# LayerNorm prologue of the attention block: finer-grained loads and statistics, six PSUM banks for the x transposes, and reordered first-group work on the tensor, vector and pool engines

A Trainium2 kernel in raw Bass, reviewed for correctness before it was run.

## The reference

~~~python
import numpy as np
import jax
import jax.numpy as jnp
def _softmax(x, axis=-1):
    return jax.nn.softmax(x, axis=axis)
def _gelu(x):
    return jax.nn.gelu(x, approximate=True)
def _silu(x):
    return jax.nn.silu(x)
def _sigmoid(x):
    return jax.nn.sigmoid(x)
def _layernorm(x, axis=-1, eps=1e-05):
    m = jnp.mean(x, axis=axis, keepdims=True)
    v = jnp.var(x, axis=axis, keepdims=True)
    return (x - m) / jnp.sqrt(v + eps)
def _scatter_add(tgt, idx, src, axis=0):
    return tgt.at[idx].add(src)
def _segment_sum(src, seg, n):
    return jax.ops.segment_sum(src, seg, n)
kernel_name = 'mk_recurrent_d1_jaxref_r8_622ddb'
def setup_inputs(seed: int=0):
    np.random.seed(seed)
    _w = jnp.asarray
    def _L0_attn_setup():
        import jax, jax.numpy as jnp
        import numpy as np
        import math
        B, S, DM = (1, 256, 512)
        H, HKV, HD = (32, 8, 128)
        EPS = 1e-06
        NEG_INF = -1e+30
        def _alibi_slopes(n_heads: int) -> np.ndarray:
            start = 2 ** (-2 ** (-(math.log2(n_heads) - 3)))
            return np.array([start * start ** i for i in range(n_heads)], dtype=np.float32)
        def _rmsnorm(t, w):
            tf = t.astype(jnp.float32)
            inv = jax.lax.rsqrt(jnp.mean(tf * tf, axis=-1, keepdims=True) + EPS)
            return (tf * inv * w).astype(t.dtype)
        key = jax.random.key(seed)
        ks = jax.random.split(key, 5)
        std = 0.02
        return {'x': jax.random.normal(ks[0], (B, S, DM), dtype=jnp.float32), 'Wq': jax.random.normal(ks[1], (H * HD, DM), dtype=jnp.float32) * std, 'Wk': jax.random.normal(ks[2], (HKV * HD, DM), dtype=jnp.float32) * std, 'Wv': jax.random.normal(ks[3], (HKV * HD, DM), dtype=jnp.float32) * std, 'Wo': jax.random.normal(ks[4], (H * HD, DM), dtype=jnp.float32).T * (std / math.sqrt(2 * 32)), 'q_norm_w': jnp.ones((HD,), dtype=jnp.float32), 'k_norm_w': jnp.ones((HD,), dtype=jnp.float32)}
    _L0_attn_in = _L0_attn_setup()
    def _L0_ffn_setup():
        import jax, jax.numpy as jnp
        import numpy as np
        GROUP_SIZE = 128
        def dequantize(imatrix, scales, zeros, group_size, out_dtype):
            rs = jnp.repeat(scales, group_size, axis=0)
            rz = jnp.repeat(zeros, group_size, axis=0)
            return ((imatrix.astype(rs.dtype) - rz.astype(rs.dtype)) * rs).astype(out_dtype)
        key = jax.random.key(seed)
        ks = jax.random.split(key, 10)
        H, I, G = (512, 1792, GROUP_SIZE)
        B, S = (4, 256)
        x = jax.random.normal(ks[0], (B, S, H), dtype=jnp.float32)
        gate_w = jax.random.randint(ks[1], (H, I), 0, 16, dtype=jnp.int32)
        gate_z = jax.random.randint(ks[2], (H // G, I), 0, 16, dtype=jnp.int32)
        gate_s = jax.random.uniform(ks[3], (H // G, I), dtype=jnp.float32) * 0.01
        up_w = jax.random.randint(ks[4], (H, I), 0, 16, dtype=jnp.int32)
        up_z = jax.random.randint(ks[5], (H // G, I), 0, 16, dtype=jnp.int32)
        up_s = jax.random.uniform(ks[6], (H // G, I), dtype=jnp.float32) * 0.01
        down_w = jax.random.randint(ks[7], (I, H), 0, 16, dtype=jnp.int32)
        down_z = jax.random.randint(ks[8], (I // G, H), 0, 16, dtype=jnp.int32)
        down_s = jax.random.uniform(ks[9], (I // G, H), dtype=jnp.float32) * 0.01
        return {'x': x, 'gate_w': gate_w, 'gate_z': gate_z, 'gate_s': gate_s, 'up_w': up_w, 'up_z': up_z, 'up_s': up_s, 'down_w': down_w, 'down_z': down_z, 'down_s': down_s}
    _L0_ffn_in = _L0_ffn_setup()
    _d = {'L0_attn_x': _L0_attn_in['x'], 'L0_attn_Wq': _L0_attn_in['Wq'], 'L0_attn_Wk': _L0_attn_in['Wk'], 'L0_attn_Wv': _L0_attn_in['Wv'], 'L0_attn_Wo': _L0_attn_in['Wo'], 'L0_attn_q_norm_w': _L0_attn_in['q_norm_w'], 'L0_attn_k_norm_w': _L0_attn_in['k_norm_w'], 'L0_ffn_gate_w': _L0_ffn_in['gate_w'], 'L0_ffn_gate_z': _L0_ffn_in['gate_z'], 'L0_ffn_gate_s': _L0_ffn_in['gate_s'], 'L0_ffn_up_w': _L0_ffn_in['up_w'], 'L0_ffn_up_z': _L0_ffn_in['up_z'], 'L0_ffn_up_s': _L0_ffn_in['up_s'], 'L0_ffn_down_w': _L0_ffn_in['down_w'], 'L0_ffn_down_z': _L0_ffn_in['down_z'], 'L0_ffn_down_s': _L0_ffn_in['down_s']}
    _x0 = _d['L0_attn_x']
    _d['L0_attn_x'] = jax.random.normal(jax.random.fold_in(jax.random.key(seed), 1), (1, 1024, 512), dtype=_x0.dtype)
    del _x0
    return _d
def reference(L0_attn_x, L0_attn_Wq, L0_attn_Wk, L0_attn_Wv, L0_attn_Wo, L0_attn_q_norm_w, L0_attn_k_norm_w, L0_ffn_gate_w, L0_ffn_gate_z, L0_ffn_gate_s, L0_ffn_up_w, L0_ffn_up_z, L0_ffn_up_s, L0_ffn_down_w, L0_ffn_down_z, L0_ffn_down_s):
    def _L0_attn_ref(x, Wq, Wk, Wv, Wo, q_norm_w, k_norm_w):
        import jax, jax.numpy as jnp
        import numpy as np
        import math
        B, S, DM = (1, 256, 512)
        H, HKV, HD = (32, 8, 128)
        EPS = 1e-06
        NEG_INF = -1e+30
        def _alibi_slopes(n_heads: int) -> np.ndarray:
            start = 2 ** (-2 ** (-(math.log2(n_heads) - 3)))
            return np.array([start * start ** i for i in range(n_heads)], dtype=np.float32)
        def _rmsnorm(t, w):
            tf = t.astype(jnp.float32)
            inv = jax.lax.rsqrt(jnp.mean(tf * tf, axis=-1, keepdims=True) + EPS)
            return (tf * inv * w).astype(t.dtype)
        b, s, _ = x.shape
        G = H // HKV
        q = (x @ Wq.T).reshape(b, s, H, HD).transpose(0, 2, 1, 3)
        k = (x @ Wk.T).reshape(b, s, HKV, HD).transpose(0, 2, 1, 3)
        v = (x @ Wv.T).reshape(b, s, HKV, HD).transpose(0, 2, 1, 3)
        q = _rmsnorm(q, q_norm_w)
        k = _rmsnorm(k, k_norm_w)
        qg = q.reshape(b, HKV, G, s, HD)
        scores = jnp.einsum('bkgqd,bksd->bkgqs', qg, k) / math.sqrt(HD)
        slopes = jnp.asarray(_alibi_slopes(H)).reshape(HKV, G)
        pos = jnp.arange(s, dtype=jnp.float32)
        rel = pos[None, :] - pos[:, None]
        bias = jnp.where(rel > 0, NEG_INF, slopes[:, :, None, None] * rel)
        attn = jax.nn.softmax(scores + bias[None], axis=-1)
        out = jnp.einsum('bkgqs,bksd->bkgqd', attn, v)
        out = out.reshape(b, H, s, HD).transpose(0, 2, 1, 3).reshape(b, s, H * HD)
        return out @ Wo.T
    def _L0_ffn_ref(x, gate_w, gate_z, gate_s, up_w, up_z, up_s, down_w, down_z, down_s):
        import jax, jax.numpy as jnp
        import numpy as np
        GROUP_SIZE = 128
        def dequantize(imatrix, scales, zeros, group_size, out_dtype):
            rs = jnp.repeat(scales, group_size, axis=0)
            rz = jnp.repeat(zeros, group_size, axis=0)
            return ((imatrix.astype(rs.dtype) - rz.astype(rs.dtype)) * rs).astype(out_dtype)
        dt = x.dtype
        gate_proj = dequantize(gate_w, gate_s, gate_z, GROUP_SIZE, dt)
        up_proj = dequantize(up_w, up_s, up_z, GROUP_SIZE, dt)
        down_proj = dequantize(down_w, down_s, down_z, GROUP_SIZE, dt)
        gate = jax.nn.silu(jnp.dot(x, gate_proj))
        up = jnp.dot(x, up_proj)
        return jnp.dot(gate * up, down_proj)
    x = L0_attn_x
    xn = _layernorm(x, axis=-1)
    s = _L0_attn_ref(xn, L0_attn_Wq, L0_attn_Wk, L0_attn_Wv, L0_attn_Wo, L0_attn_q_norm_w, L0_attn_k_norm_w)
    g = _silu(_L0_ffn_ref(xn, L0_ffn_gate_w, L0_ffn_gate_z, L0_ffn_gate_s, L0_ffn_up_w, L0_ffn_up_z, L0_ffn_up_s, L0_ffn_down_w, L0_ffn_down_z, L0_ffn_down_s))
    x = x + s * g
    return x
_drawn_inputs = setup_inputs
def setup_inputs(seed=0):
    import zlib
    import numpy as np
    out = dict(_drawn_inputs(seed))
    spreads = {'L0_attn_q_norm_w': (1.0, 0.6), 'L0_attn_k_norm_w': (1.0, 0.6)}
    factors = {'L0_attn_Wq': 8.0,
     'L0_attn_Wk': 8.0,
     'L0_attn_Wv': 5.924,
     'L0_attn_Wo': 5.873,
     'L0_ffn_gate_s': 8.0,
     'L0_ffn_up_s': 8.0,
     'L0_ffn_down_s': 8.0}
    for name, (base, spread) in spreads.items():
        noise = np.random.default_rng([zlib.crc32(name.encode()), seed]).standard_normal(out[name].shape)
        drawn = base * np.exp(spread * noise) if base else spread * noise
        out[name] = jnp.asarray(drawn.astype(out[name].dtype))
    for name, factor in factors.items():
        out[name] = (out[name] * factor).astype(out[name].dtype)
    return out
~~~

## The kernel before

This version passed the check below.

Parts that the change does not touch are left out, as marked.

~~~python
from contextlib import ExitStack
import numpy as np
import concourse.bass as bass
from concourse import mybir
F32 = mybir.dt.float32
F32R = mybir.dt.float32r
I32 = mybir.dt.int32
ALU = mybir.AluOpType
ACT = mybir.ActivationFunctionType
P = 128
TOK, DM = 1024, 512
HEADS, GROUPS, HD = 32, 8, 128
PER = HEADS // GROUPS
HID = 1792
QT = TOK // P
KT = DM // P
IT = HID // P
CH = 512
NC = TOK // CH
CT = CH // P
LN_EPS, RMS_EPS = 1e-5, 1e-6
MASKED = -1e30
TILES = list(range(QT - 1, -1, -1))
BASE = [P if t == 4 else 0 for t in range(QT)]
CUTS = [[(0, 256)], [(0, 256)], [(0, 384)], [(0, 512)], [(0, 384), (384, 256)], [(0, 512), (512, 256)],
        [(0, 512), (512, 384)], [(0, 512), (512, 512)]]
PBUF = [(0, 1024), (1024, 896), (1920, 768), (2688, 640)]
PBUF_COLS = 3328
STEP = 384
DIAG = [2048 + 1664, 2048]
PT_COLS = 2048 + 1664 + 4 * STEP + STEP
# ... lines 32 to 39 left out
PARTS = [(t, n) for t in TILES for n in range(len(parts(t)))]
LN_PARTS = QT
def part_no(h, t, n):
    return LN_PARTS + len(PARTS) * h + PARTS.index((t, n))
PRO = ["kv0", "kv1", "kv2", "kv3", "qc1_0", "ssc1_0"]
# ... lines 45 to 54 left out
FIRST, STEADY, LAST = group_order(True, False), group_order(False, False), group_order(False, True)
EPI = ["v0_0"] + [f"w{n}" for n in range(8)]
def split_by_act(name):
    return name[0] in "vq"
class Places:
    def __init__(self, kind, g=None):
        self.order = {"pro": PRO, "first": FIRST, "steady": STEADY, "last": LAST, "epi": EPI}[kind]
        hi = lambda names: sum(map(split_by_act, names))
# ... lines 63 to 87 left out
def attention(nc, stack, keep, x, wq, wkv, wo, slopes, qkw):
    sb = lambda n, shape, dt=F32: stack.enter_context(nc.sbuf_tensor(n, shape, dt))
    sem = lambda n: stack.enter_context(nc.semaphore(n))
# ... lines 91 to 105 left out
    rel = sb("rel", [P, TOK])
    junk = sb("junk", [P, HD])
    ident = sb("ident", [P, P])
    ones = sb("ones", [P, QT])
    sl = sb("sl", [P, HEADS])
    qk_w = sb("qk_w", [P, 2])
    qk = sb("qk", [P, 1])
    cst = sb("cst", [P, 3])
    stats = sb("stats", [P, QT, 6])
    mv = sb("mv", [P, QT, 2])
    var_e = sb("var_e", [P, QT])
    rstd = sb("rstd", [P, QT])
    kss, kms, kinv = sb("kss", [P, QT]), sb("kms", [P, QT]), sb("kinv", [P, QT])
    ms, root, inv, ninv, coef = (sb(n, [P, QT]) for n in ("ms", "root", "inv", "ninv", "coef"))
    low, rsum, rinv = sb("low", [P, QT]), sb("rsum", [P, QT]), sb("rinv", [P, QT])
    S = [stack.enter_context(nc.psum_tensor(f"S{n}", [P, 2 * CH], F32)) for n in range(2)]
    T = [stack.enter_context(nc.psum_tensor(f"T{n}", [P, CH], F32)) for n in range(2)]
    O = [stack.enter_context(nc.psum_tensor(f"O{n}", [P, CH], F32)) for n in range(2)]
    x_in, tab_in = sem("x_in"), sem("tab_in")
    wq_ld, wkv_ld, wo_ld = sem("wq_ld"), sem("wkv_ld"), sem("wo_ld")
    wq_split, wkv_split, wo_split = sem("wq_split"), sem("wkv_split"), sem("wo_split")
    setup, ln, ln_var, ln_rstd, xn_ready = sem("setup"), sem("ln"), sem("ln_var"), sem("ln_rstd"), sem("xn_ready")
    sT_zero, qk_ready = sem("sT_zero"), sem("qk_ready")
    tr_ready, tr_hi, tr_lo = sem("tr_ready"), sem("tr_hi"), sem("tr_lo")
    out_ready, out_hi, out_free = sem("out_ready"), sem("out_hi"), sem("out_free")
    kss_ready, kms_ready, kinv_ready, kn_ready, v_ready = (
        sem("kss_ready"), sem("kms_ready"), sem("kinv_ready"), sem("kn_ready"), sem("v_ready"))
    kt_ready, kt_hi, kt_lo = sem("kt_ready"), sem("kt_hi"), sem("kt_lo")
    root_ready, coef_ready = sem("root_ready"), sem("coef_ready")
    bias_ready, scores_ready, logits_ready = sem("bias_ready"), sem("scores_ready"), sem("logits_ready")
    exps_ready, rinv_ready, probs_ready = sem("exps_ready"), sem("rinv_ready"), sem("probs_ready")
    wq_hi, wkv_hi, wo_hi, v_hi_done = sem("wq_hi"), sem("wkv_hi"), sem("wo_hi"), sem("v_hi_done")
    SETUP = 7
    def pbuf(idx, t):
        a, w = PBUF[idx % 4]
        return pb[:, a:a + (t + 1) * P]
    def pt_lot(pt, t, n):
        k0, m = parts(t)[n]
        c, ql = t // CT, t % CT
        if k0 == 0 and c == 1:
            return pt[:, 0:4 * CH].rearrange("p (k w) -> p k w", w=CH)[:, :, ql * P:(ql + 1) * P]
        a = DIAG[c] + ql * P
        return pt[:, a:a + m * STEP].rearrange("p (k w) -> p k w", w=STEP)[:, :, 0:P]
    block = stack.enter_context(nc.Block())
    @block.sync
    def _(sp):
        for i in range(QT):
            sp.dma_start(xs[:, i, :], x[i]).then_inc(x_in, 16)
        sp.dma_start(wkv_in[:, :, :], wkv[0]).then_inc(wkv_ld, 16)
        sp.dma_start(wq_in[:, :, :], wq[0]).then_inc(wq_ld, 16)
        sp.dma_start(sl[:, :], slopes).then_inc(tab_in, 16)
        sp.dma_start(qk_w[:, :], qkw).then_inc(tab_in, 16)
        sp.dma_start(wo_in[:, :], wo[0]).then_inc(wo_ld, 16)
        def group(g, last=False):
            for j in range(PER):
                h = g * PER + j
                if j == 0 and not last:
                    sp.wait_ge(wkv_split, g + 1)
                    sp.dma_start(wkv_in[:, :, :], wkv[g + 1]).then_inc(wkv_ld, 16)
                if not (last and j == PER - 1):
                    sp.wait_ge(wq_split, h + 1)
                    sp.dma_start(wq_in[:, :, :], wq[h + 1]).then_inc(wq_ld, 16)
                    sp.wait_ge(wo_split, h + 1)
                    sp.dma_start(wo_in[:, :], wo[h + 1]).then_inc(wo_ld, 16)
        group(0)
        with sp.Fori(1, GROUPS - 1) as g:
            group(g)
        group(GROUPS - 1, last=True)
    @block.gpsimd
    def _(pool):
        g_ = nc.gpsimd
        g_.memset(ones[:, :], 1.0).then_inc(setup, 1)
        g_.memset(cst[:, 0:1], -0.5).then_inc(setup, 1)
        g_.memset(cst[:, 1:2], 0.5).then_inc(setup, 1)
        g_.memset(cst[:, 2:3], -1.0).then_inc(setup, 1)
        g_.memset(ident[:, :], 0.0).then_inc(setup, 1)
        g_.iota(rel[:, :], pattern=[[1, TOK]], base=-(TOK - P), channel_multiplier=-1,
                allow_small_or_imprecise_dtypes=True).then_inc(setup, 1)
        pool.wait_ge(setup, 6)
        g_.affine_select(out=ident[:, :], in_=ident[:, :], compare_op=ALU.not_equal, fill=1.0, base=0,
                         pattern=[[-1, P]], channel_multiplier=1).then_inc(setup, 1)
        g_.affine_select(out=rel[:, :], in_=rel[:, :], compare_op=ALU.is_ge, fill=MASKED, base=TOK - P,
                         pattern=[[-1, TOK]], channel_multiplier=1).then_inc(setup, 1)
        for c in range(NC):
            a, _, _ = pt_range(c, CT * c + 3)
            for pt in (pt_h, pt_l):
                g_.memset(f(pt[:, a:a + P]), 0.0).then_inc(setup, 1)
        def lo_part(lo, src, hi, hi_done, done, n):
            pool.wait_ge(hi_done, n + 1)
            g_.tensor_tensor(lo, src, f(hi), ALU.subtract).then_inc(done, 1)
        def wq_lo(h):
            lo_part(wq_l[:, :, :], wq_in[:, :, :], wq_h[:, :, :], wq_hi, wq_split, h)
        def wkv_lo(g):
            lo_part(wkv_l[:, :, :], wkv_in[:, :, :], wkv_h[:, :, :], wkv_hi, wkv_split, g)
        def wo_lo(h, j):
            lo_part(wo_l[:, j, :], wo_in[:, :], wo_h[:, j, :], wo_hi, wo_split, h)
        def norms(h, c, value):
            cs = slice(c * CT, (c + 1) * CT)
            n = h * 2 + (1 - c)
            pool.wait_ge(out_free, value)
            half = lambda k: cst[:, k:k + 1].to_broadcast([P, CT])
            g_.tensor_tensor(root[:, cs], ms[:, cs], half(1), ALU.pow).then_inc(root_ready, 1)
            g_.tensor_tensor(inv[:, cs], ms[:, cs], half(0), ALU.pow).then_inc(root_ready, 1)
            pool.wait_ge(root_ready, n * 2 + 2)
            g_.tensor_tensor(ninv[:, cs], inv[:, cs], half(2), ALU.mult).then_inc(coef_ready, 1)
            slope = sl[:, bass.ds(h, 1)] if not isinstance(h, int) else sl[:, h:h + 1]
            g_.tensor_tensor(coef[:, cs], root[:, cs], slope.to_broadcast([P, CT]),
                             ALU.mult).then_inc(coef_ready, 1)
        def bias(h, idx):
            t = TILES[idx]
            c = t // CT
            pool.wait_ge(coef_ready, h * 4 + (2 - c) * 2)
            if idx < 4:
                if not (isinstance(h, int) and h == 0):
                    prev = TILES[idx + 4]
                    pool.wait_ge(tr_ready, part_no(h - 1, prev, len(parts(prev)) - 1) + 1)
            else:
                prev = TILES[idx - 4]
                pool.wait_ge(tr_ready, part_no(h, prev, len(parts(prev)) - 1) + 1)
            w = (t + 1) * P
            g_.tensor_tensor(pbuf(idx, t), rel[:, TOK - w:TOK], coef[:, t:t + 1].to_broadcast([P, w]),
                             ALU.mult).then_inc(bias_ready, 1)
        def k_norm(g):
            pool.wait_ge(kms_ready, g + 1)
            g_.tensor_tensor(kinv[:, :], kms[:, :], cst[:, 0:1].to_broadcast([P, QT]),
                             ALU.pow).then_inc(kinv_ready, 1)
            pool.wait_ge(kinv_ready, g + 1)
            g_.tensor_tensor(kv[:, :, 0:HD], kv[:, :, 0:HD],
                             kinv[:, :].rearrange("p (k o) -> p k o", o=1).to_broadcast([P, QT, HD]),
                             ALU.mult).then_inc(kn_ready, 1)
        pool.wait_ge(setup, SETUP + 5)
        pool.wait_ge(ln_var, 1)
        g_.tensor_tensor(rstd[:, :], var_e[:, :], cst[:, 0:1].to_broadcast([P, QT]), ALU.pow).then_inc(ln_rstd, 1)
        wkv_lo(0)
        wq_lo(0)
        pool.wait_ge(tr_ready, LN_PARTS)
        g_.memset(s_acc[:, :], 0.0).then_inc(sT_zero, 1)
        pool.wait_ge(tab_in, 32)
        norms(0, 1, Places("pro").n("ssc1_0"))
        bias(0, 0)
        bias(0, 1)
        k_norm(0)
        def group(g, kind):
            at = Places(kind, g)
            last = kind == "last"
            for j in range(PER):
                h = g * PER + j
                more = not (last and j == PER - 1)
                bias(h, 2)
                bias(h, 3)
                if j == 0 and not last:
                    wkv_lo(g + 1)
                wo_lo(h, j)
                if more:
                    wq_lo(h + 1)
                norms(h, 0, at.n(f"ssc0_{j}"))
                if j == 0:
                    lo_part(v_l[:, :, :], kv[:, :, HD:2 * HD], v_h[:, :, :], v_hi_done, v_ready, g)
                bias(h, 4)
                bias(h, 5)
# ... lines 266 to 279 left out
    def _(act):
        a_ = nc.scalar
        def lot(h, t, n):
            no = part_no(h, t, n)
            m = parts(t)[n][1]
            act.wait_ge(tr_ready, no + 1)
            bank = T[PARTS.index((t, n)) % 2]
            a_.activation(pt_lot(pt_h, t, n), bank[:, 0:m * P].rearrange("p (k w) -> p k w", w=P),
                          ACT.Copy).then_inc(tr_hi, 1)
        def lots(h, t):
            for n in range(len(parts(t))):
                lot(h, t, n)
# ... lines 292 to 296 left out
        def q_hi(at, name):
            cs = slice(CH * (name[2] == "1"), CH * (name[2] == "1") + CH)
            act.wait_ge(out_ready, at.n(name))
            a_.activation(q_h[:, cs], O[at.bank(name)][:, :], ACT.Copy)
            a_.activation(sq[:, cs], O[at.bank(name)][:, :], ACT.Square).then_inc(out_hi, 1)
        def v_hi(at, name, j):
            cs = slice(CH * (name[1] == "1"), CH * (name[1] == "1") + CH)
            act.wait_ge(out_ready, at.n(name))
            a_.activation(oT_h[:, j, cs], O[at.bank(name)][:, :], ACT.Copy).then_inc(out_hi, 1)
        def k_squares(at, names, g):
            for name in names:
                act.wait_ge(out_free, at.n(name))
                for k in (2 * int(name[2]), 2 * int(name[2]) + 1):
                    if not (isinstance(g, int) and g * QT + k == 0):
                        act.wait_ge(kss_ready, g * QT + k)
                    a_.activation(junk[:, :], kv[:, k, 0:HD], ACT.Square,
                                  accum_out=kss[:, k:k + 1]).then_inc(kss_ready, 1)
        def wq_hi_part(h):
            act.wait_ge(wq_ld, h * 16 + 16)
            a_.activation(wq_h[:, :, :], wq_in[:, :, :], ACT.Copy).then_inc(wq_hi, 1)
        def wkv_hi_part(g):
            act.wait_ge(wkv_ld, g * 16 + 16)
            a_.activation(wkv_h[:, :, :], wkv_in[:, :, :], ACT.Copy).then_inc(wkv_hi, 1)
        def wo_hi_part(h, j):
            act.wait_ge(wo_ld, h * 16 + 16)
            a_.activation(wo_h[:, j, :], wo_in[:, :], ACT.Copy).then_inc(wo_hi, 1)
        wkv_hi_part(0)
        wq_hi_part(0)
        for i in range(QT):
            act.wait_ge(tr_ready, i + 1)
            a_.activation(xh[:, :, i * P:(i + 1) * P], T[i % 2][:, :].rearrange("p (k w) -> p k w", w=P),
                          ACT.Copy).then_inc(tr_hi, 1)
        pro = Places("pro")
        k_squares(pro, ["kv0", "kv1", "kv2", "kv3"], 0)
        q_hi(pro, "qc1_0")
        def group(g, kind):
            at = Places(kind, g)
            act.wait_ge(qk_ready, 1)
            act.wait_ge(kt_ready, g + 1)
            a_.activation(kT_h[:, :], S[0][:, :], ACT.Copy, scale=qk[:, 0:1]).then_inc(kt_hi, 1)
            for j in range(PER):
                h = g * PER + j
                more = not (kind == "last" and j == PER - 1)
                prev = not (kind == "first" and j == 0)
                if prev:
                    lots(h - 1, 1)
                    lots(h - 1, 0)
                if j > 0:
                    exp(h, 0)
# ... lines 346 to 353 left out
                if j == 0:
                    a_.activation(v_h[:, :, :], kv[:, :, HD:2 * HD], ACT.Copy).then_inc(v_hi_done, 1)
                lots(h, 7)
                wo_hi_part(h, j)
# ... lines 358 to 369 left out
                exp(h, 5)
                exp(h, 6)
                lots(h, 3)
                if kind != "last":
                    k_squares(at, [f"kv{j}"], g + 1)
                lots(h, 2)
                v_hi(at, f"v1_{j}", j)
                exp(h, 7)
        group(0, "first")
        with act.Fori(1, GROUPS - 1) as g:
            group(g, "steady")
        group(GROUPS - 1, "last")
        lots(HEADS - 1, 1)
        lots(HEADS - 1, 0)
        v_hi(Places("epi"), "v0_0", PER - 1)
    @block.vector
    def _(dve):
        v_ = nc.vector
        for i in range(QT):
            dve.wait_ge(x_in, 16 * QT)
            v_.bn_stats(stats[:, i, :], xs[:, i, :]).then_inc(ln, 1)
        for i in range(QT):
            dve.wait_ge(ln, i + 1)
            v_.bn_aggr(mv[:, i, :], stats[:, i, :]).then_inc(ln, 1)
        dve.wait_ge(ln, 2 * QT)
        v_.tensor_scalar(var_e[:, :], mv[:, :, 1], LN_EPS, None, ALU.add).then_inc(ln_var, 1)
        dve.wait_ge(ln_rstd, 1)
        for i in range(QT):
            v_.tensor_scalar(xs[:, i, :], xs[:, i, :], mv[:, i, 0:1], rstd[:, i:i + 1], ALU.subtract,
                             ALU.mult).then_inc(xn_ready, 1)
        dve.wait_ge(tab_in, 32)
        v_.tensor_tensor(qk[:, :], qk_w[:, 0:1], qk_w[:, 1:2], ALU.mult).then_inc(qk_ready, 1)
        for i in range(QT):
            dve.wait_ge(tr_hi, i + 1)
            cs = slice(i * P, (i + 1) * P)
            v_.tensor_tensor(xl[:, :, cs], T[i % 2][:, :].rearrange("p (k w) -> p k w", w=P), f(xh[:, :, cs]),
                             ALU.subtract).then_inc(tr_lo, 1)
        def lot(h, t, n):
            m = parts(t)[n][1]
            dve.wait_ge(tr_hi, part_no(h, t, n) + 1)
            bank = T[PARTS.index((t, n)) % 2]
            v_.tensor_tensor(pt_lot(pt_l, t, n), bank[:, 0:m * P].rearrange("p (k w) -> p k w", w=P),
                             f(pt_lot(pt_h, t, n)), ALU.subtract).then_inc(tr_lo, 1)
        def lots(h, t):
            for n in range(len(parts(t))):
                lot(h, t, n)
        def logits(h, idx):
            t = TILES[idx]
            n = h * QT + (idx + 1)
            dve.compute_val(n)
            dve.wait_ge(setup, SETUP + 5)
            dve.wait_ge(bias_ready, n)
            dve.wait_ge(scores_ready, n)
            v_.tensor_tensor_reduce(out=pbuf(idx, t), in0=S[idx % 2][:, BASE[t]:BASE[t] + (t + 1) * P],
                                    in1=pbuf(idx, t), scale=ninv[:, t:t + 1], scalar=3e38, op0=ALU.add,
                                    op1=ALU.min, accum_out=low[:, idx:idx + 1]).then_inc(logits_ready, 1)
        def normalise(h, idx):
            dve.wait_ge(exps_ready, h * QT + (idx + 1))
            v_.reciprocal(rinv[:, idx:idx + 1], rsum[:, idx:idx + 1]).then_inc(rinv_ready, 1)
            t = TILES[idx]
            dve.wait_ge(rinv_ready, h * QT + (idx + 1))
            v_.tensor_scalar(pbuf(idx, t), pbuf(idx, t), rinv[:, idx:idx + 1], None, ALU.mult
                             ).then_inc(probs_ready, 1)
        def q_lo(at, name):
            cs = slice(CH * (name[2] == "1"), CH * (name[2] == "1") + CH)
            dve.wait_ge(out_hi, at.hi(name))
            v_.tensor_tensor(q_l[:, cs], O[at.bank(name)][:, :], f(q_h[:, cs]), ALU.subtract).then_inc(out_free, 1)
        def v_lo(at, name, j):
            cs = slice(CH * (name[1] == "1"), CH * (name[1] == "1") + CH)
            dve.wait_ge(out_hi, at.hi(name))
            v_.tensor_tensor(oT_l[:, j, cs], O[at.bank(name)][:, :], f(oT_h[:, j, cs]),
                             ALU.subtract).then_inc(out_free, 1)
        def mean_sq(at, name):
            cs = slice(CT * (name[3] == "1"), CT * (name[3] == "1") + CT)
            dve.wait_ge(out_ready, at.n(name))
            v_.tensor_scalar(ms[:, cs], O[at.bank(name)][:, 0:CT], HD * RMS_EPS, None,
                             ALU.add).then_inc(out_free, 1)
        def kv_copy(at, names, g):
            for name in names:
                k = 2 * int(name[2])
                dve.wait_ge(v_ready, g)
                dve.wait_ge(out_ready, at.n(name))
                v_.tensor_copy(kv[:, k:k + 2, :], O[at.bank(name)][:, :].rearrange("p (k w) -> p k w", w=2 * HD)
                               ).then_inc(out_free, 1)
        def k_mean_sq(g):
            dve.wait_ge(kss_ready, g * QT + QT)
            v_.tensor_scalar(kms[:, :], kss[:, :], 1.0 / HD, RMS_EPS, ALU.mult, ALU.add).then_inc(kms_ready, 1)
        def project(at, name, unit):
            m, c = divmod(unit, NC)
            dst = sT[:, m, c * CH:(c + 1) * CH]
            dve.wait_ge(out_ready, at.n(name))
            v_.tensor_tensor(dst, O[at.bank(name)][:, :], dst, ALU.add).then_inc(out_free, 1)
        pro = Places("pro")
        for n in range(4):
            dve.wait_ge(out_ready, pro.n(f"kv{n}"))
            v_.tensor_copy(kv[:, 2 * n:2 * n + 2, :], O[pro.bank(f"kv{n}")][:, :].rearrange("p (k w) -> p k w", w=2 * HD)
                           ).then_inc(out_free, 1)
        q_lo(pro, "qc1_0")
        mean_sq(pro, "ssc1_0")
        k_mean_sq(0)
        dve.wait_ge(sT_zero, 1)
        def group(g, kind):
            at = Places(kind, g)
            last = kind == "last"
            if kind != "first":
                normalise(g * PER - 1, 7)
            dve.wait_ge(kt_hi, g + 1)
            v_.scalar_tensor_tensor(out=kT_l[:, :], in0=S[0][:, :], scalar=qk[:, 0:1], in1=f(kT_h[:, :]),
                                    op0=ALU.mult, op1=ALU.subtract).then_inc(kt_lo, 1)
            for j in range(PER):
                h = g * PER + j
                nx = (j + 1) % PER
                more = not (last and j == PER - 1)
                prev = not (kind == "first" and j == 0)
                w = not (kind == "first" and j < 2)
                unit = 4 * (j % 2)
                if prev and j > 0:
                    normalise(h - 1, 7)
# ... lines 488 to 554 left out
    def _(pe):
        mm = nc.tensor.matmul
        def products(out, terms, between=None, done=0):
            n = 0
            for ah, al, bh, bl in terms:
# ... lines 560 to 565 left out
        def take(at, name):
            first2 = at.order is PRO and at.order.index(name) < 2
            if not first2:
                pe.wait_ge(out_free, at.n(name, more=-1))
            return O[at.bank(name)]
        def lot(h, t, n):
            idx = TILES.index(t)
            k0, m = parts(t)[n]
            no = part_no(h, t, n)
            pe.wait_ge(probs_ready, h * QT + (idx + 1))
            pe.wait_ge(tr_lo, no - 1)
            bank = T[PARTS.index((t, n)) % 2]
            for k in range(m):
                ins = nc.tensor.transpose(bank[:, k * P:(k + 1) * P],
                                          pbuf(idx, t)[:, (k0 + k) * P:(k0 + k + 1) * P], ident[:, :])
            ins.then_inc(tr_ready, 1)
        def lots(h, t):
            for n in range(len(parts(t))):
                lot(h, t, n)
        def scores(h, idx):
            t = TILES[idx]
            if not (isinstance(h, int) and h == 0 and idx < 2):
                pe.wait_ge(logits_ready, h * QT + (idx - 1))
            bank = S[idx % 2]
            qs = slice(t * P, (t + 1) * P)
            cuts = CUTS[t]
            for q, last in ((q_h, False), (q_l, True)):
                for k0, w in cuts:
# ... lines 594 to 597 left out
                    else:
                        ins = mm(out, q[:, qs], kT_h[:, k0:k0 + w], start=False, stop=True)
            ins.then_inc(scores_ready, 1)
        def values(at, name, h, wait, between=None):
            c = int(name[1])
            out = take(at, name)
            last_t = c * CT
            pe.wait_ge(tr_lo, part_no(h, last_t, len(parts(last_t)) - 1) + 1)
            if wait is not None:
                pe.wait_ge(v_ready, wait)
            n = CT * (c + 1)
            for kt in range(n):
                a, w, q0 = pt_range(c, kt)
                o = out[:, q0:q0 + w]
                for i, (v, pt) in enumerate(((v_h, pt_h), (v_h, pt_l), (v_l, pt_h))):
                    ins = mm(o, v[:, kt, :], pt[:, a:a + w], start=(kt + i == 0), stop=(kt == n - 1 and i == 2))
                    for work in (between or {}).get(3 * kt + i + 1, ()):
                        work()
            ins.then_inc(out_ready, 1)
        def q_proj(at, name, h, between=None):
            c = int(name[2])
            out = take(at, name)
            pe.wait_ge(wq_split, h + 1)
            cs = slice(c * CH, (c + 1) * CH)
            products(out[:, :], [(wq_h[:, k, :], wq_l[:, k, :], xh[:, k, cs], xl[:, k, cs]) for k in range(KT)],
                     between).then_inc(out_ready, 1)
        def sums(at, name, of, i):
            c = int(name[3])
            if i == 0:
                take(at, name)
                pe.wait_ge(out_hi, at.hi(of))
            a = (c * CT + i) * P
            ins = mm(O[at.bank(name)][:, i:i + 1], sq[:, a:a + P], ones[:, 0:1], start=True, stop=True)
            if i == CT - 1:
                ins.then_inc(out_ready, 1)
        def sums_between(at, name, of, after):
            return {n: [lambda i=i: sums(at, name, of, i)] for i, n in enumerate(after)}
        def kv_proj(at, name, g, between=None):
            out = take(at, name)
            pe.wait_ge(wkv_split, g + 1)
            for i in range(2):
                a = (2 * int(name[2]) + i) * P
                ins = products(out[:, i * 2 * HD:(i + 1) * 2 * HD],
                               [(xh[:, k, a:a + P], xl[:, k, a:a + P], wkv_h[:, k, :], wkv_l[:, k, :])
                                for k in range(KT)], between, i * 3 * KT)
            ins.then_inc(out_ready, 1)
        def k_transposes(g):
            pe.wait_ge(kn_ready, g + 1)
            if not (isinstance(g, int) and g == 0):
                pe.wait_ge(logits_ready, g * (PER * QT) - 1)
            for k in range(QT):
                ins = nc.tensor.transpose(S[0][:, k * P:(k + 1) * P], kv[:, k, 0:HD], ident[:, :])
            ins.then_inc(kt_ready, 1)
        def project(at, name, unit, h0, v0):
            m, c = divmod(unit, NC)
            j0 = 0 if v0 == "v0_2" else 2
            out = take(at, name)
            pe.wait_ge(wo_split, h0 + 2)
            pe.wait_ge(out_free, at.n(v0))
            ms_, cs = slice(m * P, (m + 1) * P), slice(c * CH, (c + 1) * CH)
            products(out[:, :], [(wo_h[:, j, ms_], wo_l[:, j, ms_], oT_h[:, j, cs], oT_l[:, j, cs])
                                 for j in (j0, j0 + 1)]).then_inc(out_ready, 1)
        pe.wait_ge(setup, SETUP + 5)
        for i in range(QT):
            pe.wait_ge(xn_ready, i + 1)
            if i >= 2:
                pe.wait_ge(tr_lo, i - 1)
            for k in range(KT):
                ins = nc.tensor.transpose(T[i % 2][:, k * P:(k + 1) * P], xs[:, i, k * P:(k + 1) * P], ident[:, :])
            ins.then_inc(tr_ready, 1)
        pro = Places("pro")
        pe.wait_ge(tr_lo, LN_PARTS)
        for n in range(4):
            kv_proj(pro, f"kv{n}", 0)
        q_proj(pro, "qc1_0", 0)
        for i in range(CT):
            sums(pro, "ssc1_0", "qc1_0", i)
        def group(g, kind):
            at = Places(kind, g)
            last = kind == "last"
            k_transposes(g)
            for j in range(PER):
                h = g * PER + j
                nx = (j + 1) % PER
                more = not (last and j == PER - 1)
                prev = not (kind == "first" and j == 0)
                def w_unit(n, h=h, j=j):
                    if kind == "first" and j < 2:
                        return
                    project(at, f"w{n}_{j}", 4 * (j % 2) + n, h - 2 - j % 2, f"v0_{j - j % 2}")
                if j > 0:
                    scores(h, 0)
                if prev:
                    lots(h - 1, 1)
                q_proj(at, f"qc0_{j}", h, {6: [lambda h=h: lots(h - 1, 0)]} if prev else None)
                if j == 0:
                    pe.wait_ge(kt_lo, g + 1)
                    scores(h, 0)
                scores(h, 1)
                if prev:
                    values(at, f"v0_{j}", h - 1, None, sums_between(at, f"ssc0_{j}", f"qc0_{j}", (9, 10, 11, 12)))
                else:
                    for i in range(CT):
                        sums(at, f"ssc0_{j}", f"qc0_{j}", i)
                lots(h, 7)
                scores(h, 2)
                w_unit(0)
                lot(h, 6, 0)
                w_unit(1)
                lot(h, 6, 1)
                scores(h, 3)
                lot(h, 5, 0)
                if more:
# ... lines 711 to 738 left out
def ffn(nc, stack, keep, xT, mats, down_sc, outT):
    sb = lambda n, shape, dt=F32: stack.enter_context(nc.sbuf_tensor(n, shape, dt))
    sem = lambda n: stack.enter_context(nc.semaphore(n))
# ... lines 742 to 745 left out
    KIND = ("gate", "up", "down")
# ... lines 747 to 757 left out
    gate_ps = [stack.enter_context(nc.psum_tensor(f"gate_ps{c}", [P, CH], F32)) for c in range(NC)]
    up_ps = [stack.enter_context(nc.psum_tensor(f"up_ps{c}", [P, CH], F32)) for c in range(NC)]
    y_ps = [stack.enter_context(nc.psum_tensor(f"y_ps{n}", [P, CH], F32)) for n in range(4)]
    UNITS = KT * NC
# ... lines 762 to 771 left out
    LOADS = {"gate": 3, "up": 3, "down": 2}
    @block.sync
    def _(sp):
        def load(k, i, first=False):
            if not first:
                sp.wait_ge(w_ready[k], i)
            sp.dma_start(w_in[k][:, :], mats[k][0][i]).then_inc(ld[k], 16)
            sp.dma_start(z_in[k][:, :], mats[k][1][i].to_broadcast([P, CH])).then_inc(ld[k], 16)
            if k != "down":
                sp.dma_start(s_in[k][:, :], mats[k][2][i].to_broadcast([P, CH])).then_inc(ld[k], 16)
        for k in KIND:
            load(k, 0, first=True)
        sp.dma_start(dsc[:, :, :], down_sc).then_inc(dsc_in, 16)
        sp.dma_start(xt[:, :, :], xT).then_inc(xt_in, 16)
        with sp.Fori(1, IT) as i:
            for k in KIND:
                load(k, i)
        for u in range(UNITS):
            m, c = divmod(u, NC)
            sp.wait_ge(fin_ready, u + 1)
            sp.dma_start(outT[:, m, c * CH:(c + 1) * CH], xt[:, m, c * CH:(c + 1) * CH]).then_inc(stored, 16)
        sp.wait_ge(stored, 16 * UNITS)
    @block.gpsimd
    def _(pool):
        g_ = nc.gpsimd
        g_.memset(yT[:, :, :], 0.0).then_inc(y_zero, 1)
        def scale(k, i):
            pool.wait_ge(w_diff[k], i + 1)
            g_.tensor_tensor(w_f[k][:, :], w_f[k][:, :], s_in[k][:, :], ALU.mult).then_inc(w_scaled[k], 1)
        def weights(k, i, b):
            pool.wait_ge(w_hi[k], i + 1)
            g_.tensor_tensor(w_l[k][b][:, :], w_f[k][:, :], f(w_h[k][b][:, :]), ALU.subtract
                             ).then_inc(w_ready[k], 1)
        def hidden_lo(i, c, b):
            cs = slice(c * CH, (c + 1) * CH)
            pool.wait_ge(h_hi, i * NC + (c + 1))
            g_.tensor_tensor(h_l[b][:, cs], hid[c][:, :], f(h_h[b][:, cs]), ALU.subtract).then_inc(h_lo, 1)
        def step(i, b, last=False):
            if not last:
# ... lines 811 to 831 left out
    def _(act):
        a_ = nc.scalar
        def weights(k, i, b, wait=None):
            act.wait_ge(w_diff[k] if k == "down" else w_scaled[k], i + 1)
            if wait is not None:
                act.wait_ge(*wait)
            a_.activation(w_h[k][b][:, :], w_f[k][:, :], ACT.Copy).then_inc(w_hi[k], 1)
        def step(i, b, first=False, last=False):
            for c in range(NC):
                cs = slice(c * CH, (c + 1) * CH)
                act.wait_ge(gate_ready, i * NC + (c + 1))
                if not first:
                    act.wait_ge(hid_ready, i * NC + (c - 1))
                a_.activation(sg[c][:, :], gate_ps[c][:, :], ACT.Silu).then_inc(sg_ready, 1)
                act.wait_ge(hid_ready, i * NC + (c + 1))
                if not (first):
                    act.wait_ge(y_ready, (i - 1) * UNITS)
                a_.activation(h_h[b][:, cs], hid[c][:, :], ACT.Copy).then_inc(h_hi, 1)
                if last:
                    continue
# ... lines 852 to 865 left out
        for u in range(UNITS):
            m, c = divmod(u, NC)
            cs = slice(c * CH, (c + 1) * CH)
            act.wait_ge(y_added, UNITS * (IT - 1) + u + 1)
            a_.activation(yT[:, m, cs], yT[:, m, cs], ACT.Silu).then_inc(silu_ready, 1)
    @block.vector
    def _(dve):
# ... lines 873 to 875 left out
        def hidden(i, c, first=False):
            dve.wait_ge(sg_ready, i * NC + (c + 1))
            dve.wait_ge(up_ready, i * NC + (c + 1))
            if not first:
                dve.wait_ge(h_lo, i * NC + (c - 1))
            v_.tensor_tensor(hid[c][:, :], sg[c][:, :], up_ps[c][:, :], ALU.mult).then_inc(hid_ready, 1)
        def add(i, units):
            for u in units:
                m, c = divmod(u, NC)
# ... lines 885 to 889 left out
                v_.scalar_tensor_tensor(out=dst, in0=y_ps[u % 4][:, :], scalar=sc, in1=dst, op0=ALU.mult,
                                        op1=ALU.add).then_inc(y_added, 1)
        def diff(i, kinds):
            for k in kinds:
                dve.wait_ge(ld[k], i * (16 * LOADS[k]) + 16 * LOADS[k])
                if not (isinstance(i, int) and i == 0):
                    dve.wait_ge(w_ready[k], i)
                v_.tensor_tensor(w_f[k][:, :], w_in[k][:, :], z_in[k][:, :], ALU.subtract).then_inc(w_diff[k], 1)
        def step(i, first=False, last=False):
            hidden(i, 0, first)
# ... lines 900 to 918 left out
        for u in range(UNITS):
            m, c = divmod(u, NC)
            cs = slice(c * CH, (c + 1) * CH)
            dve.wait_ge(silu_ready, u + 1)
            v_.tensor_tensor(yT[:, m, cs], yT[:, m, cs], sT[:, m, cs], ALU.mult).then_inc(prod_ready, 1)
            dve.wait_ge(prod_ready, u + 1)
            v_.tensor_tensor(xt[:, m, cs], xt[:, m, cs], yT[:, m, cs], ALU.add).then_inc(fin_ready, 1)
# ... lines 926 to 967 left out
def program(nc, x, xT, wq, wkv, wo, slopes, qkw, gate, up, down, down_sc, outT):
    with ExitStack() as keep_stack:
        keep = {
            "xh": keep_stack.enter_context(nc.sbuf_tensor("xh", [P, KT, TOK], F32R)),
            "xl": keep_stack.enter_context(nc.sbuf_tensor("xl", [P, KT, TOK], F32R)),
            "s": keep_stack.enter_context(nc.sbuf_tensor("s_acc", [P, KT * TOK], F32)),
# ... lines 974 to 981 left out
def kernel(**inputs):
# ... lines 983 to 1007 left out
    d = {n: nc.dram_tensor(f"in_{n}", v.shape, mybir.dt.from_np(v.dtype), kind="ExternalInput").ap()
         for n, v in arrays.items()}
    outT = nc.dram_tensor("outT", (P, KT, TOK), F32, kind="ExternalOutput").ap()
# ... lines 1011 to 1017 left out
~~~

## The change

The change shortens the start-up of the attention phase. Each x tile gets its own load semaphore, and the LayerNorm statistics and rstd are computed in two halves, so normalising starts before all of x has arrived. The transposes of normalised x rotate through six PSUM banks (both T banks and the four halves of S, idle at that point) instead of two. Each K/V projection waits only for the two token tiles it reads, and K normalisation and the first `qc0_0` projection move earlier in their engines' streams.

~~~diff
--- before.py
+++ after.py
@@ -120,12 +120,15 @@
     low, rsum, rinv = sb("low", [P, QT]), sb("rsum", [P, QT]), sb("rinv", [P, QT])
     S = [stack.enter_context(nc.psum_tensor(f"S{n}", [P, 2 * CH], F32)) for n in range(2)]
     T = [stack.enter_context(nc.psum_tensor(f"T{n}", [P, CH], F32)) for n in range(2)]
     O = [stack.enter_context(nc.psum_tensor(f"O{n}", [P, CH], F32)) for n in range(2)]
-    x_in, tab_in = sem("x_in"), sem("tab_in")
+    LN_BANKS = [T[0][:, :], T[1][:, :]] + [S[n // 2][:, n % 2 * CH:(n % 2 + 1) * CH] for n in range(4)]
+    x_in = [sem(f"x_in{i}") for i in range(QT)]
+    tab_in = sem("tab_in")
     wq_ld, wkv_ld, wo_ld = sem("wq_ld"), sem("wkv_ld"), sem("wo_ld")
     wq_split, wkv_split, wo_split = sem("wq_split"), sem("wkv_split"), sem("wo_split")
-    setup, ln, ln_var, ln_rstd, xn_ready = sem("setup"), sem("ln"), sem("ln_var"), sem("ln_rstd"), sem("xn_ready")
+    setup, ln_st, ln_mv, ln_var, ln_rstd, xn_ready = (
+        sem("setup"), sem("ln_st"), sem("ln_mv"), sem("ln_var"), sem("ln_rstd"), sem("xn_ready"))
     sT_zero, qk_ready = sem("sT_zero"), sem("qk_ready")
     tr_ready, tr_hi, tr_lo = sem("tr_ready"), sem("tr_hi"), sem("tr_lo")
     out_ready, out_hi, out_free = sem("out_ready"), sem("out_hi"), sem("out_free")
     kss_ready, kms_ready, kinv_ready, kn_ready, v_ready = (
@@ -149,10 +152,11 @@
     block = stack.enter_context(nc.Block())
     @block.sync
     def _(sp):
         for i in range(QT):
-            sp.dma_start(xs[:, i, :], x[i]).then_inc(x_in, 16)
-        sp.dma_start(wkv_in[:, :, :], wkv[0]).then_inc(wkv_ld, 16)
+            sp.dma_start(xs[:, i, :], x[i]).then_inc(x_in[i], 16)
+            if i == CT - 1:
+                sp.dma_start(wkv_in[:, :, :], wkv[0]).then_inc(wkv_ld, 16)
         sp.dma_start(wq_in[:, :, :], wq[0]).then_inc(wq_ld, 16)
         sp.dma_start(sl[:, :], slopes).then_inc(tab_in, 16)
         sp.dma_start(qk_w[:, :], qkw).then_inc(tab_in, 16)
         sp.dma_start(wo_in[:, :], wo[0]).then_inc(wo_ld, 16)
@@ -233,19 +237,22 @@
             g_.tensor_tensor(kv[:, :, 0:HD], kv[:, :, 0:HD],
                              kinv[:, :].rearrange("p (k o) -> p k o", o=1).to_broadcast([P, QT, HD]),
                              ALU.mult).then_inc(kn_ready, 1)
         pool.wait_ge(setup, SETUP + 5)
-        pool.wait_ge(ln_var, 1)
-        g_.tensor_tensor(rstd[:, :], var_e[:, :], cst[:, 0:1].to_broadcast([P, QT]), ALU.pow).then_inc(ln_rstd, 1)
-        wkv_lo(0)
+        for c in range(NC):
+            cs = slice(c * CT, (c + 1) * CT)
+            pool.wait_ge(ln_var, c + 1)
+            g_.tensor_tensor(rstd[:, cs], var_e[:, cs], cst[:, 0:1].to_broadcast([P, CT]), ALU.pow).then_inc(ln_rstd, 1)
+            if c == 0:
+                wkv_lo(0)
         wq_lo(0)
         pool.wait_ge(tr_ready, LN_PARTS)
         g_.memset(s_acc[:, :], 0.0).then_inc(sT_zero, 1)
         pool.wait_ge(tab_in, 32)
+        k_norm(0)
         norms(0, 1, Places("pro").n("ssc1_0"))
         bias(0, 0)
         bias(0, 1)
-        k_norm(0)
         def group(g, kind):
             at = Places(kind, g)
             last = kind == "last"
             for j in range(PER):
@@ -323,9 +330,9 @@
         wkv_hi_part(0)
         wq_hi_part(0)
         for i in range(QT):
             act.wait_ge(tr_ready, i + 1)
-            a_.activation(xh[:, :, i * P:(i + 1) * P], T[i % 2][:, :].rearrange("p (k w) -> p k w", w=P),
+            a_.activation(xh[:, :, i * P:(i + 1) * P], LN_BANKS[i % 6].rearrange("p (k w) -> p k w", w=P),
                           ACT.Copy).then_inc(tr_hi, 1)
         pro = Places("pro")
         k_squares(pro, ["kv0", "kv1", "kv2", "kv3"], 0)
         q_hi(pro, "qc1_0")
@@ -384,27 +391,42 @@
         v_hi(Places("epi"), "v0_0", PER - 1)
     @block.vector
     def _(dve):
         v_ = nc.vector
-        for i in range(QT):
-            dve.wait_ge(x_in, 16 * QT)
-            v_.bn_stats(stats[:, i, :], xs[:, i, :]).then_inc(ln, 1)
-        for i in range(QT):
-            dve.wait_ge(ln, i + 1)
-            v_.bn_aggr(mv[:, i, :], stats[:, i, :]).then_inc(ln, 1)
-        dve.wait_ge(ln, 2 * QT)
-        v_.tensor_scalar(var_e[:, :], mv[:, :, 1], LN_EPS, None, ALU.add).then_inc(ln_var, 1)
-        dve.wait_ge(ln_rstd, 1)
-        for i in range(QT):
-            v_.tensor_scalar(xs[:, i, :], xs[:, i, :], mv[:, i, 0:1], rstd[:, i:i + 1], ALU.subtract,
-                             ALU.mult).then_inc(xn_ready, 1)
-        dve.wait_ge(tab_in, 32)
-        v_.tensor_tensor(qk[:, :], qk_w[:, 0:1], qk_w[:, 1:2], ALU.mult).then_inc(qk_ready, 1)
-        for i in range(QT):
-            dve.wait_ge(tr_hi, i + 1)
-            cs = slice(i * P, (i + 1) * P)
-            v_.tensor_tensor(xl[:, :, cs], T[i % 2][:, :].rearrange("p (k w) -> p k w", w=P), f(xh[:, :, cs]),
-                             ALU.subtract).then_inc(tr_lo, 1)
+        def ln_stats(tiles):
+            for i in tiles:
+                dve.wait_ge(x_in[i], 16)
+                v_.bn_stats(stats[:, i, :], xs[:, i, :]).then_inc(ln_st, 1)
+        def ln_variance(c):
+            tiles = range(c * CT, (c + 1) * CT)
+            for i in tiles:
+                dve.wait_ge(ln_st, i + 1)
+                v_.bn_aggr(mv[:, i, :], stats[:, i, :]).then_inc(ln_mv, 1)
+            dve.wait_ge(ln_mv, (c + 1) * CT)
+            cs = slice(c * CT, (c + 1) * CT)
+            v_.tensor_scalar(var_e[:, cs], mv[:, cs, 1], LN_EPS, None, ALU.add).then_inc(ln_var, 1)
+        def ln_normalise(tiles):
+            for i in tiles:
+                dve.wait_ge(ln_rstd, i // CT + 1)
+                v_.tensor_scalar(xs[:, i, :], xs[:, i, :], mv[:, i, 0:1], rstd[:, i:i + 1], ALU.subtract,
+                                 ALU.mult).then_inc(xn_ready, 1)
+        def ln_lo(tiles):
+            for i in tiles:
+                dve.wait_ge(tr_hi, i + 1)
+                cs = slice(i * P, (i + 1) * P)
+                v_.tensor_tensor(xl[:, :, cs], LN_BANKS[i % 6].rearrange("p (k w) -> p k w", w=P),
+                                 f(xh[:, :, cs]), ALU.subtract).then_inc(tr_lo, 1)
+        ln_stats(range(0, 4))
+        ln_variance(0)
+        ln_stats(range(4, 6))
+        ln_normalise(range(0, 4))
+        ln_stats(range(6, 8))
+        ln_variance(1)
+        ln_lo(range(0, 2))
+        ln_normalise(range(4, 6))
+        ln_lo(range(2, 4))
+        ln_normalise(range(6, 8))
+        ln_lo(range(4, 6))
         def lot(h, t, n):
             m = parts(t)[n][1]
             dve.wait_ge(tr_hi, part_no(h, t, n) + 1)
             bank = T[PARTS.index((t, n)) % 2]
@@ -460,14 +482,18 @@
             dve.wait_ge(out_ready, at.n(name))
             v_.tensor_tensor(dst, O[at.bank(name)][:, :], dst, ALU.add).then_inc(out_free, 1)
         pro = Places("pro")
         for n in range(4):
+            if n == 1:
+                ln_lo(range(6, 8))
+                dve.wait_ge(tab_in, 32)
+                v_.tensor_tensor(qk[:, :], qk_w[:, 0:1], qk_w[:, 1:2], ALU.mult).then_inc(qk_ready, 1)
             dve.wait_ge(out_ready, pro.n(f"kv{n}"))
             v_.tensor_copy(kv[:, 2 * n:2 * n + 2, :], O[pro.bank(f"kv{n}")][:, :].rearrange("p (k w) -> p k w", w=2 * HD)
                            ).then_inc(out_free, 1)
+        k_mean_sq(0)
         q_lo(pro, "qc1_0")
         mean_sq(pro, "ssc1_0")
-        k_mean_sq(0)
         dve.wait_ge(sT_zero, 1)
         def group(g, kind):
             at = Places(kind, g)
             last = kind == "last"
@@ -657,25 +683,32 @@
             ms_, cs = slice(m * P, (m + 1) * P), slice(c * CH, (c + 1) * CH)
             products(out[:, :], [(wo_h[:, j, ms_], wo_l[:, j, ms_], oT_h[:, j, cs], oT_l[:, j, cs])
                                  for j in (j0, j0 + 1)]).then_inc(out_ready, 1)
         pe.wait_ge(setup, SETUP + 5)
-        for i in range(QT):
-            pe.wait_ge(xn_ready, i + 1)
-            if i >= 2:
-                pe.wait_ge(tr_lo, i - 1)
-            for k in range(KT):
-                ins = nc.tensor.transpose(T[i % 2][:, k * P:(k + 1) * P], xs[:, i, k * P:(k + 1) * P], ident[:, :])
-            ins.then_inc(tr_ready, 1)
         pro = Places("pro")
-        pe.wait_ge(tr_lo, LN_PARTS)
+        def ln_transposes(tiles):
+            for i in tiles:
+                pe.wait_ge(xn_ready, i + 1)
+                if i >= 6:
+                    pe.wait_ge(tr_lo, i - 5)
+                for k in range(KT):
+                    ins = nc.tensor.transpose(LN_BANKS[i % 6][:, k * P:(k + 1) * P],
+                                              xs[:, i, k * P:(k + 1) * P], ident[:, :])
+                ins.then_inc(tr_ready, 1)
+        ln_transposes(range(0, 6))
         for n in range(4):
+            pe.wait_ge(tr_lo, 2 * n + 2)
             kv_proj(pro, f"kv{n}", 0)
+            if n == 0:
+                ln_transposes(range(6, 8))
         q_proj(pro, "qc1_0", 0)
         for i in range(CT):
             sums(pro, "ssc1_0", "qc1_0", i)
         def group(g, kind):
             at = Places(kind, g)
             last = kind == "last"
+            if kind == "first":
+                q_proj(at, "qc0_0", 0)
             k_transposes(g)
             for j in range(PER):
                 h = g * PER + j
                 nx = (j + 1) % PER
@@ -688,9 +721,11 @@
                 if j > 0:
                     scores(h, 0)
                 if prev:
                     lots(h - 1, 1)
-                q_proj(at, f"qc0_{j}", h, {6: [lambda h=h: lots(h - 1, 0)]} if prev else None)
+                    q_proj(at, f"qc0_{j}", h, {6: [lambda h=h: lots(h - 1, 0)]})
+                elif j > 0:
+                    q_proj(at, f"qc0_{j}", h)
                 if j == 0:
                     pe.wait_ge(kt_lo, g + 1)
                     scores(h, 0)
                 scores(h, 1)
~~~

## The check

The check is the build for the chip, then a run in the instruction-level simulator with its race detector on. The run must end, and the outputs must be finite and agree with the reference within bounds. The ways it can end:

A. it passes
B. a data race: two accesses to the same memory (SBUF, PSUM or DRAM) that nothing orders, a PSUM bank conflict among them
C. a semaphore race: a wait that different increments can meet, or an increment or clear that is not ordered with a wait and can change what the wait sees
D. deadlock or hang: instructions wait on each other for ever, whether the build finds the cycle, the simulator stops, or the run times out
E. NaN or inf turns up in an output or on the way
F. wrong values: finite, but they differ from the reference by more than the check allows
G. a read of memory that was never written or still holds another tile's data, or an access out of bounds
H. the build refuses the kernel: no space, an operand or instruction that the hardware rules do not allow, or a check of the builder such as low-precision accumulation
I. the chip stops the program with an error

## The review, before the run

**Bank reuse in `LN_BANKS`.** S0 and S1 are two banks each, so the six entries are six distinct banks. Tiles 0–5 use fresh banks. Tile 6 reuses T0 and tile 7 reuses T1, guarded by `pe.wait_ge(tr_lo, i - 5)`, that is 1 and 2. `tr_lo` reaches 1 only after ACT has read tile 0 (`tr_hi`) and DVE has subtracted it, so both readers are finished.

**Handover of S and T to attention.** This place deserves the least trust, because S gains a new earlier user and `scores(0, 1)` skips its `logits_ready` wait. Before kv3, PE executes `pe.wait_ge(tr_lo, 2 * n + 2)` with n=3, which is 8. All LN reads of S0 and S1 are therefore complete before `k_transposes(0)` or any score. The first two parts have numbers 8 and 9. They wait for `tr_lo` 7 and 8 and use T0 and T1, last held by tiles 6 and 7, so the parity still matches.

**Early K/V projections.** kv n reads x tiles 2n and 2n+1, and `tr_lo >= 2n+2` covers both hi and lo for them. Concurrent writes to `xh`/`xl` go to other token columns. The old prologue already had ACT writing tile i+1 of `xh` while DVE read tile i. `qc1_0` reads tiles 4–7 after the wait for 8.

**LayerNorm chain.**
- `x_in[i]` has one DMA and a wait of 16, so no wait can be met by another load's increments.
- `ln_st` counts to 8 and is waited per tile. `ln_mv` is waited at 4 and 8.
- `ln_var` and `ln_rstd` each count to 2, waited at `c + 1` and `i // CT + 1`.
- The in-place write of `xs` follows its `bn_stats` read through `ln_st`.
- The halves of `var_e` and `rstd` are disjoint columns. `mv[:, cs, 1]` and `var_e[:, cs]` are both [P, 4].

**Deadlock trace.**
- Pool computes rstd half 0, then `wkv_lo(0)`, which needs only ACT's first instruction and a DMA, then half 1.
- DVE `ln_lo(0..1)` needs ACT past `wq_hi_part(0)`, also a DMA, and PE transposes 0 and 1, already normalised.
- PE transposes 4 and 5 need `ln_normalise(4..5)`, which follows `ln_lo(0..1)`, whose transposes PE has already issued.
- DVE then waits for kv0, which needs `tr_lo >= 2` and `wkv_split`, both available.
- PE transposes 6 and 7 need `xn_ready` 7 and 8, issued on DVE before its kv0 copy.
- `ln_lo(6..7)` precedes the kv1 copy, while PE's kv1 needs only `tr_lo >= 4`. kv2 needs kv0 freed, and kv3 needs `tr_lo` 8 and kv1 freed. No cycle appears.

**Reordered tails.** `k_mean_sq(0)` now precedes `q_lo`. It needs eight `kss_ready` increments, which ACT makes after the four kv copies and before `q_hi`. Pool's `k_norm(0)` needs `kms_ready`, then `norms` needs `out_free` 6; DVE supplies both in that order. The in-place scaling of `kv` still follows every square through `kss_ready` and `kms_ready`.

**Early `qc0_0`.** It remains the first O user after `ssc1_0`, so bank parity and counts do not move. It takes O0 once `qc1_0` is freed. The loop skips it for the first head and issues it for every other head, so it is neither lost nor duplicated. `k_transposes` does not depend on its consumers.

**Other buffers.** `s_acc` is zeroed only after `tr_ready` 8. That still follows every transpose of `xs`, which appears to share this memory. `qk` is written before ACT waits on `qk_ready`, and DVE reads it after `kt_hi`, so that read is ordered.

**Build and numerics.** There are eight more semaphores, about 50 in the visible attention code against the 256 on the core, of which some are reserved. There are no new tensors. Slicing and rearranging an access pattern already occurs through `pbuf` and `bank`. Each transpose stays inside one bank and fully writes what is read. The arithmetic is unchanged.

Chances: A 92%, B 3%, C 1%, D 2%, E 0.5%, F 0.5%, G 0.5%, H 0.5%, I 0%.
Forecast: A.

## The result

The version passed the check.

## Which parts matter

Each of these was run through the same check:

- the change without its part at lines 467 to 672 (from `q_lo(pro, "qc1_0")`) of the kernel before: read memory that it had not written, or went out of bounds ("RuntimeError: Attempt to read data for psum tensor S0 (id: 1) accessed memory that's uninitialized")

## Why

**Transpose banks.** `LN_BANKS` names six distinct banks: T0, T1 and the two halves of each of S0 and S1. Three engines index it with the same `i % 6`: PE's transpose, ACT's copy to `xh` and DVE's subtraction for `xl`. They must move together, and the one run with a part left out shows this.

That run reverted lines 467 to 672. PE's stretch there is its LayerNorm loop, the `tr_lo` waits before the projections and the placing of the last two transposes. PE then wrote `T[i % 2]` while ACT and DVE kept `LN_BANKS[i % 6]`. For i=2, PE writes T0, but ACT's `tr_ready` wait for 3 lets it read `LN_BANKS[2]`, the first half of S0. No instruction has written S0 by then, since `k_transposes(0)` comes later. The tool named S0 as uninitialised. The waits before that read were satisfied; the address was wrong. That variant also holds a cycle which the run did not reach: the restored `pe.wait_ge(tr_lo, LN_PARTS)` stands before kv0, while DVE's kept `ln_lo(range(6, 8))` follows its wait for kv0.

**Reuse and handover.** Tiles 6 and 7 return to T0 and T1 behind `pe.wait_ge(tr_lo, i - 5)`, which is 1 and 2. DVE increments `tr_lo` only after its own read, which itself waited for ACT's `tr_hi`, so both readers are done.

S passes to attention without a wait that counts its LayerNorm readers: `k_transposes(0)` and the first `scores` skip `logits_ready`, and `kn_ready` and `kt_lo` count other work. PE's `pe.wait_ge(tr_lo, 2 * n + 2)` at n=3, a wait for 8 earlier in the same stream, covers those readers directly. Capping that wait at 6 would still cover every S bank (tiles 2 to 5); kv3's columns of `xl` would then rest on the `out_free` wait in `take`, since DVE's kv1 copy follows `ln_lo(range(6, 8))` (not run).

**Partial waits.** kv n reads token tiles 2n and 2n+1, and `2 * n + 2` covers those and the tiles before them. A wait of `2 * n` would leave those columns to PE's waits on `xn_ready` and `out_free`, which DVE raises from instructions placed after the matching `ln_lo` (not run).

**Load semaphores.** The old code waited for the full `16 * QT` on one semaphore. The new code waits per tile, and `x_in[i]` gives each load its own counter. A single counter with `16 * (i + 1)` could be met by increments from later loads; the Trainium skill's page "DMA: Bandwidth & Descriptors" describes that effect (not run here).

**Placement of the last DVE subtractions.** On PE, the wait for `tr_lo` 8 stands before kv3's products. On DVE, `ln_lo(range(6, 8))` stands before the kv1 copy. Had it stood after the kv3 copy, DVE would wait for kv3's `out_ready` before raising `tr_lo` to 8, while PE waited for 8 before producing kv3. That is a cycle (not run).

**Reordered tails.** ACT raises all eight `kss_ready` counts before `q_hi`, so `k_mean_sq(0)` may precede `q_lo`. Pool then finds `kms_ready` first and `out_free` for `ssc1_0` second, the order in which DVE supplies them. `qc0_0` is issued once: `prev` is false only for the first head of the first group, which the `if prev` test skips. The `elif j > 0` branch therefore never runs.

**Not settled.** The left-out part mixed PE's loop with the move of `k_mean_sq(0)`, and the failure explains only the bank mismatch. No run isolates the `k_mean_sq(0)` move, the split load semaphores, the `k_norm(0)` move or the early `qc0_0`. The body of `Places` and the declaration of `xs` are among the lines left out, so the O-bank counts and any sharing between `xs` and `s_acc` rest on the pass itself.

## On a chip

The pass does not show whether the prologue is faster on a chip; no timing is shown. The Trainium skill's page "PSUM — Partial Sum Buffer" says two engines on one bank and quadrant at once raise an error, and in the code the `tr_ready`, `tr_hi` and `tr_lo` chain keeps PE, ACT and DVE apart on each LayerNorm bank. No chip run is shown to confirm it.

## The review in hindsight

The forecast was right. The deciding step was the handover paragraph: it named S as gaining "a new earlier user", noticed that `scores(0, 1)` skips its wait, and closed the gap with "`pe.wait_ge(tr_lo, 2 * n + 2)` with n=3, which is 8". Following the deadlock trace in engine order settled the other main risk.

Two small things were left unsaid. The review treated `LN_BANKS` through distinct banks and reuse, but did not state that PE, ACT and DVE must use the same index. The run with the part left out failed precisely there. It also said the loop issues `qc0` "for every other head" without noting that the `elif j > 0` branch is dead, because `prev` already covers every such head.

## What to carry to other kernels

When a rotation of buffers changes its length, check that the writer and every reader use the same new index: in the run with PE's part left out, the waits before the failing read were met and the read still went to a bank that nobody had written. When a phase borrows a bank that a later phase takes without a wait, find the earlier wait in the same engine's stream that covers all the borrower's readers. When a wait for all loads is split into waits per tile, give each load in flight its own semaphore, as the Trainium skill's page "DMA: Bandwidth & Descriptors" advises.
